# A change to a kernel

A Trainium2 kernel in Tile for eight cores. Each change is traced through the code before it is run; then its result is given, and at the end why.

## The inputs

From the reference program:

~~~python
kernel_name = 'mk_conv_attn_hybrid_d2_conv_nchw1024_r4_29b6e8'
~~~

The reference program's inputs, by name, type and shape, before any split over the cores:

~~~text
x: bfloat16 [16, 256, 14, 14]
L0_conv_w1: bfloat16 [64, 256, 1, 1]
L0_conv_b1: bfloat16 [64]
L0_conv_g1: bfloat16 [64]
L0_conv_be1: bfloat16 [64]
L0_conv_w2: bfloat16 [64, 64, 3, 3]
L0_conv_b2: bfloat16 [64]
L0_conv_g2: bfloat16 [64]
L0_conv_be2: bfloat16 [64]
L0_conv_w3: bfloat16 [256, 64, 1, 1]
L0_conv_b3: bfloat16 [256]
L0_conv_g3: bfloat16 [256]
L0_conv_be3: bfloat16 [256]
L0_conv_residual_scale: bfloat16 [1]
L1_attn_w_qkv: bfloat16 [256, 768]
L1_attn_w_out: bfloat16 [256, 256]
L1_attn_b_out: bfloat16 [256]
L1_ffn_gate_w: bfloat16 [256, 8]
L1_ffn_gate_b: bfloat16 [8]
L1_ffn_w1: bfloat16 [8, 256, 1024]
L1_ffn_b1: bfloat16 [8, 1024]
L1_ffn_w2: bfloat16 [8, 1024, 256]
L1_ffn_b2: bfloat16 [8, 256]
~~~

## The kernel

This version passes the check below. Parts that the changes do not touch are left out, as marked.

~~~python
import contextlib
from concourse import bass, mybir
from concourse.kernels.custom_comms.operand import get_peer_info
from concourse.libnrt import PhysicalAddress, logical_to_physical_core_id
ACT = mybir.ActivationFunctionType
ALU = mybir.AluOpType
AX = mybir.AxisListType
F32 = mybir.dt.float32
BF = mybir.dt.bfloat16
GROUPS = [list(range(8))]
CAP, XCAP = 128, 64
def input_shard_spec():
    return {"x": (("core_a", "core_b", "hbm"), None, None, None)}
def kernel(tc, ins, outs):
    nc = tc.nc
    out = outs[0]
    V, S, T, G = nc.vector, nc.scalar, nc.tensor, nc.gpsimd
    with tc.sbuf_pool(name="const", bufs=1) as cp, tc.sbuf_pool(name="act", bufs=1) as ap_, \
            tc.sbuf_pool(name="ffn", bufs=4) as fp, \
            contextlib.ExitStack() as stages:
        psB = stages.enter_context(tc.psum_pool(name="psB", bufs=4))
        stage = stages.enter_context(contextlib.ExitStack())
        psA = stage.enter_context(tc.psum_pool(name="psA", bufs=4))
        def psum(name, dt=F32):
            pool = psB if name[:2] in ("y1", "y2", "y3", "tp", "hq", "yp") else psA
            return pool.tile([128, 512 if dt == F32 else 1024], dt, name=name, tag="w")
        def sb(shape, dt, name):
            return ap_.tile(shape, dt, name=name)
        def after(inst, *others):
            for o in others:
                tc.add_manual_dep(inst.ins, o.ins.name, mybir.DependencyInfo(
                    mybir.DependencyClass.NoSync, mybir.DependencyReason.SCHED_ONLY), reason="order on the engine")
            return inst
        ident = cp.tile([128, 128], BF, name="ident")
        G.memset(ident[:], 1.0)
        G.affine_select(out=ident[:], in_=ident[:], compare_op=ALU.is_equal, fill=0.0,
                        base=0, pattern=[[-1, 128]], channel_multiplier=1)
        ident2 = cp.tile([64, 2, 64], BF, name="ident2")
        G.memset(ident2[:], 1.0)
        G.affine_select(out=ident2[:], in_=ident2[:], compare_op=ALU.is_equal, fill=0.0,
                        base=0, pattern=[[0, 2], [-1, 64]], channel_multiplier=1)
        id2 = ident2[:].rearrange("p a b -> p (a b)")
        def keep_warm(n, behind, to, start=False, cols=240):
            for _ in range(n):
                behind = after(T.matmul(to, ident[:], wqkv[:, 0, 0:cols], start=start, stop=True, skip_group_check=True), behind)
        w1n = cp.tile([64, 256], BF, name="w1n")
        nc.sync.dma_start(out=w1n[:], in_=ins["L0_conv_w1"][:].rearrange("o i a b -> o (i a b)"))
        x_sb = cp.tile([128, 2, 2, 196], BF, name="x_sb")
        for b, eng in enumerate((nc.scalar, nc.sync)):
            eng.dma_start(out=x_sb[:, b].rearrange("p j n -> p (j n)"),
                          in_=ins["x"][b].rearrange("(p j) h w -> p (j h w)", j=2))
        w2n = cp.tile([64, 2, 576], BF, name="w2n")
        nc.sync.dma_start(out=w2n[:], in_=ins["L0_conv_w2"][:].rearrange("o i a b -> o (i a b)").unsqueeze(1).to_broadcast([64, 2, 576]))
        rsb = cp.tile([128, 1], BF, name="rsb")
        nc.scalar.dma_start(out=rsb[:], in_=ins["L0_conv_residual_scale"][:].unsqueeze(0).to_broadcast([128, 1]))
        NP = 4
        prow = cp.tile([NP, 2, 64], BF, name="prow")
        for i, n, eng in ((0, "g1", nc.sync), (1, "be1", G), (2, "g2", nc.sync), (3, "be2", G)):
            eng.dma_start(out=prow[i:i + 1], in_=ins["L0_conv_" + n][:].unsqueeze(0).unsqueeze(1).to_broadcast([1, 2, 64]))
        wout = cp.tile([128, 2, 256], BF, name="wout")
        nc.sync.dma_start(out=wout[:], in_=ins["L1_attn_w_out"][:].rearrange("(c p) d -> p c d", p=128))
        gwb = cp.tile([128, 2, 8], BF, name="gwb")
        nc.sync.dma_start(out=gwb[:], in_=ins["L1_ffn_gate_w"][:].rearrange("(p j) e -> p j e", j=2))
        gbb = cp.tile([1, 8], BF, name="gbb")
        nc.sync.dma_start(out=gbb[:], in_=ins["L1_ffn_gate_b"][:].unsqueeze(0))
        colb = cp.tile([128, 3, 2], BF, name="colb")
        w3n = cp.tile([128, 2, 2, 64], BF, name="w3n")
        nc.sync.dma_start(out=w3n[:], in_=ins["L0_conv_w3"][:].rearrange("(m j) i a b -> m j (i a b)", j=2).unsqueeze(2).to_broadcast([128, 2, 2, 64]))
        for i, n in enumerate(["L0_conv_g3", "L0_conv_be3", "L1_attn_b_out"]):
            nc.sync.dma_start(out=colb[:, i, :], in_=ins[n][:].rearrange("(p j) -> p j", j=2))
        wqkv = cp.tile([128, 2, 768], BF, name="wqkv")
        nc.sync.dma_start(out=wqkv[:], in_=ins["L1_attn_w_qkv"][:].rearrange("(p j) f -> p j f", j=2))
        bo = cp.tile([1, 256], BF, name="bo")
        nc.sync.dma_start(out=bo[:], in_=ins["L1_attn_b_out"][:].unsqueeze(0))
        b1row = cp.tile([64, 128], BF, name="b1row")
        nc.sync.dma_start(out=b1row[:], in_=ins["L1_ffn_b1"][:].rearrange("e (c p) -> (e c) p", p=128))
        b2sb = cp.tile([8, 256], BF, name="b2sb")
        nc.sync.dma_start(out=b2sb[:], in_=ins["L1_ffn_b2"][:])
        eps = cp.tile([128, 1], F32, name="eps")
        V.memset(eps[:], 1e-5)
        ones = cp.tile([128, 128], BF, name="ones")
        V.memset(ones[:], 1.0 / 256)
        every = sb([128, 8, 784], BF, "every")
        hp = sb([128, 2, 16, 16], BF, "hp")
        V.memset(hp[:], 0.0)
        sp = cp.tile([128, 1], F32, name="sp")
        warm = cp.tile([128, 1], F32, name="warm")
        first = S.activation(out=warm[:], in_=eps[:], func=ACT.Softplus)
        soft = after(S.activation(out=sp[:], in_=rsb[:], func=ACT.Softplus), first)
        sqrt_in = after(S.activation(out=warm[:], in_=eps[:], func=ACT.Sqrt), soft)
        w1T = cp.tile([128, 2, 128], BF, name="w1T")
        pt = psum("pt1")
        for j in range(2):
            T.matmul(pt[:, j * 128:(j + 1) * 128], w1n[:].rearrange("o (p j) -> o j p", j=2)[:, j, :], id2, start=True, stop=True)
        V.tensor_copy(out=w1T[:].rearrange("p j o -> p (j o)"), in_=pt[:, 0:256])
        def exchange(mine, every):
            with tc.collective(replica_groups=GROUPS, shared_outs=[every[:]], sems=1) as cc:
                (recv,) = cc.sems
                inc = cc.remote_dma_broadcast_einops(every[:], mine[:], remote_sem=recv, repeat="R p f -> S p R f")
                cc.wait_inc(recv, inc, acquire=[every[:]])
        class BN:
            def __init__(self, k, name):
                self.k, self.name = k, name
                self.mine = sb([128, k, 2, 6], F32, name + "m")
                self.every = sb([128, 8, k * 12], F32, name + "e")
            def stats(self, i, b, y):
                self.last = V.bn_stats(out=self.mine[:, i, b, :], in_=y)
            def finish(self, gs, bes):
                k, name = self.k, self.name
                exchange(self.mine[:].rearrange("p k b s -> p (k b s)"), self.every)
# ... lines 111 to 129 left out
        par = cp.tile([128, NP], F32, name="par")
        pt4 = psum("pt4", BF)
        T.transpose(pt4[:, 0:NP], prow[:].rearrange("q a b -> q (a b)"), ident[0:NP, 0:NP])
        V.tensor_copy(out=par[:], in_=pt4[:, 0:NP])
        w2T = cp.tile([128, 9, 128], BF, name="w2T")
# ... lines 135 to 143 left out
        w3T = cp.tile([128, 2, 128], BF, name="w3T")
# ... lines 145 to 147 left out
        A, B = bn1.finish(par[:, 0:1], par[:, 1:2])
        after(bn1.root, w2act)
        def relu_split(ys, A, B, his, name):
            us = [sb([128, 196], F32, f"{name}{b}") for b in range(2)]
            prev = V.tensor_scalar(out=us[0][:], in0=ys[0][:, 0:196], scalar1=A[:], scalar2=B[:], op0=ALU.mult, op1=ALU.add)
            act = S.activation(out=us[1][:], in_=ys[1][:, 0:196], func=ACT.Identity, bias=B[:], scale=A[:])
            for u, hi in zip(us, his):
                uv = u[:].rearrange("p (h w) -> p h w", h=14)
                a = after(V.tensor_scalar(out=hi, in0=uv, scalar1=0.0, scalar2=None, op0=ALU.max), prev)
                prev = after(V.scalar_tensor_tensor(out=hi[64:128], in0=uv[64:128], scalar=0.0, in1=hi[64:128], op0=ALU.max, op1=ALU.subtract), a)
            return act
        def late(inst):
            tc.add_manual_dep(inst.ins, bn1.done.ins.name, mybir.DependencyInfo(
                mybir.DependencyClass.Sync, mybir.DependencyReason.DATA), reason="after the first exchange")
# ... lines 162 to 169 left out
        one_r = cp.tile([128, 128], BF, name="one_r")
        late(G.memset(one_r[:], 1.0))
        woutA = cp.tile([128, 2, 272], BF, name="woutA")
        for j in range(2):
            after(S.copy(out=woutA[:, :, j * 136:j * 136 + 128], in_=wout[:].rearrange("p c (m j) -> p j c m", j=2)[:, j]), u1a)
        identG = cp.tile([128, 2, 136], BF, name="identG")
# ... lines 176 to 178 left out
        after(S.copy(out=w3T[:].rearrange("p j o -> p (j o)"), in_=pt3[:, 0:256]), u1a)
        col = cp.tile([128, 2, 2], F32, name="col")
        after(V.tensor_scalar(out=col[:].rearrange("p a j -> p (a j)"), in0=colb[:, 0:2].rearrange("p a j -> p (a j)"), scalar1=sp[:],
                              scalar2=None, op0=ALU.mult), bn2.last)
        A, B = bn2.finish(par[:, 2:3], par[:, 3:4])
# ... lines 184 to 196 left out
        woutT = cp.tile([128, 2, 2, 128], BF, name="woutT")
        after(S.copy(out=woutT[:].rearrange("p j c i -> p (j c i)"), in_=wtp[:, 0:512]), u2a)
        wgp = psum("wgp")
        for c in range(2):
            for j in range(2):
                T.matmul(wgp[:, c * 8:(c + 1) * 8], woutT[:, j, c, :], gwb[:, j, :], start=j == 0, stop=j == 1)
        for j in range(2):
            T.matmul(wgp[0:98, 16:24], one_r[:, 0:98], gwb[:, j, :], start=j == 0, stop=j == 1)
        T.matmul(wgp[0:98, 24:32], one_r[0:1, 0:98], gbb[:], start=True, stop=True)
        for j in range(2):
            T.matmul(wgp[0:1, 32:40], colb[:, 2, j:j + 1], gwb[:, j, :], start=j == 0, stop=j == 1)
        wgf = cp.tile([128, 2, 8], F32, name="wgf")
        sgb = cp.tile([98, 2, 8], F32, name="sgb")
        bgf = cp.tile([1, 8], F32, name="bgf")
        bor = cp.tile([1, 272], BF, name="bor")
        after(V.tensor_copy(out=wgf[:].rearrange("p c e -> p (c e)"), in_=wgp[:, 0:16]), bn3.last)
        after(V.tensor_copy(out=sgb[:].rearrange("p c e -> p (c e)"), in_=wgp[0:98, 16:32]), bn3.last)
        after(V.tensor_copy(out=bgf[:], in_=wgp[0:1, 32:40]), bn3.last)
        for j in range(2):
            late(G.tensor_copy(out=bor[:, j * 136:j * 136 + 128], in_=bo[:].rearrange("o (m j) -> o j m", j=2)[:, j]))
        V.tensor_copy(out=bor[:, 128:136], in_=bgf[:])
        V.tensor_tensor(out=bor[:, 264:272], in0=bgf[:], in1=bor[:, 128:136], op=ALU.subtract)
        V.tensor_copy(out=woutA[:, :, 128:136], in_=wgf[:])
        V.tensor_tensor(out=woutA[:, :, 264:272], in0=wgf[:], in1=woutA[:, :, 128:136], op=ALU.subtract)
        b1c = cp.tile([128, 64], F32, name="b1c")
        pt5 = psum("pt5", BF)
        T.transpose(pt5[:, 0:64], b1row[:], ident[0:64, 0:64])
        S.copy(out=b1c[:], in_=pt5[:, 0:64])
        b2A = cp.tile([8, 2, 128], BF, name="b2A")
        late(G.tensor_copy(out=b2A[:], in_=b2sb[:].rearrange("e (m j) -> e j m", j=2)))
        mask = cp.tile([128, 8, 16], F32, name="mask")
        late(G.memset(mask[:], 1.0))
        late(G.affine_select(out=mask[:], in_=mask[:], compare_op=ALU.is_ge, fill=0.0,
                            base=0, pattern=[[-16, 8], [0, 16]], channel_multiplier=1))
        late(G.affine_select(out=mask[:], in_=mask[:], compare_op=ALU.is_ge, fill=0.0,
                            base=15, pattern=[[16, 8], [0, 16]], channel_multiplier=-1))
        upper = cp.tile([98, 98], BF, name="upper")
        late(G.memset(upper[:], 1.0))
        late(G.affine_select(out=upper[:], in_=upper[:], compare_op=ALU.is_ge, fill=0.0, base=0, pattern=[[1, 98]], channel_multiplier=-1))
        iota = cp.tile([128, CAP + XCAP], BF, name="iota")
        etie = cp.tile([128, 8], F32, name="etie")
        late(G.iota(etie[:], pattern=[[1, 8]], base=0, channel_multiplier=0, allow_small_or_imprecise_dtypes=True))
        late(G.tensor_scalar(out=etie[:], in0=etie[:], scalar1=1.0 / 16, scalar2=None, op0=ALU.mult))
        late(G.iota(iota[:], pattern=[[1, CAP + XCAP]], base=1, channel_multiplier=0, allow_small_or_imprecise_dtypes=True))
        late(G.memset(every[:], 0.0))
        A, B = bn3.finish(col[:, 0], col[:, 1])
        tu = sb([128, 2, 2, 196], F32, "tu")
        t1h = sb([128, 2, 2, 196], BF, "t1h")
        t1l = sb([128, 2, 2, 196], BF, "t1l")
        z = sb([128, 2, 2, 196], BF, "z")
        last = None
        tp = [psum(f"tp{i}") for i in range(4)]
        zero = cp.tile([1, 272], BF, name="zero")
        V.memset(zero[:], 0.0)
        for i in range(4):
            mm = T.matmul(tp[i][0:98, 0:272], one_r[0:1, 0:98], zero[:], start=True, stop=True)
            if i == 1:
                keep_warm(10, mm, tp[1][:, 272:512])
        idle = tp[3][:, 272:512]
        chan = lambda i: tp[i][0:98, 0:272].rearrange("p (j m) -> p j m", j=2)[:, :, 0:128]
        xb = sb([128, 2, 196], F32, "xb")
        yb = sb([128, 2, 196], F32, "yb")
        for j in range(2):
            V.tensor_scalar(out=xb[:, j], in0=x_sb[:, 0, j], scalar1=B[:, j:j + 1], scalar2=None, op0=ALU.add)
            S.activation(out=yb[:, j], in_=y3[1][:, j * 196:(j + 1) * 196], func=ACT.Identity, scale=A[:, j:j + 1], bias=B[:, j:j + 1])
        for j in range(2):
            V.scalar_tensor_tensor(out=tu[:, 0, j], in0=y3[0][:, j * 196:(j + 1) * 196], scalar=A[:, j:j + 1], in1=xb[:, j], op0=ALU.mult, op1=ALU.add)
        V.tensor_tensor(out=tu[:, 1], in0=yb[:], in1=x_sb[:, 1], op=ALU.add)
# ... lines 265 to 273 left out
        keep_warm(8, mm, psum("dm")[:, 0:240], True)
        def norms(src, bs_, mv, rs, nm, name):
            for k, t in enumerate(src):
                V.bn_stats(out=bs_[:, k, :], in_=t)
                V.bn_aggr(out=mv[:, k, :], in_=bs_[:, k, :])
            root = S.activation(out=rs[:, :, 0], in_=mv[:, :, 1], func=ACT.Sqrt, bias=eps[0:98])
            V.reciprocal(out=rs[:], in_=rs[:])
            V.scalar_tensor_tensor(out=nm[:], in0=mv[:, :, 0:1], scalar=-1.0, in1=rs[:], op0=ALU.mult, op1=ALU.mult)
            return root
        bs_, mv, rs, nm = ([sb([98, 2, n], F32, f"{x}1{b}") for b in range(2)] for x, n in (("bs", 6), ("mv", 2), ("rs", 1), ("nm", 1)))
        zt1 = [sb([98, 2, 256], BF, f"zt1{b}") for b in range(2)]
        chain, root = [], [None, None]
        def step(inst):
            if chain:
                after(inst, chain[-1])
            chain.append(inst)
        def stat(i):
            step(V.bn_stats(out=bs_[i // 2][:, i % 2, :], in_=chan(i)))
        def aggr(i):
            step(V.bn_aggr(out=mv[i // 2][:, i % 2, :], in_=bs_[i // 2][:, i % 2, :]))
            if i % 2:
                root[i // 2] = S.activation(out=rs[i // 2][:, :, 0], in_=mv[i // 2][:, :, 1], func=ACT.Sqrt, bias=eps[0:98])
        def scales(b):
            step(V.reciprocal(out=rs[b][:], in_=rs[b][:]))
            step(V.scalar_tensor_tensor(out=nm[b][:], in0=mv[b][:, :, 0:1], scalar=-1.0, in1=rs[b][:], op0=ALU.mult, op1=ALU.mult))
        def apply(b):
            zv = zt1[b][:].rearrange("p s (j m) -> p s j m", j=2)
            root.append(S.activation(out=zv[:, 0], in_=chan(2 * b), func=ACT.Identity, scale=rs[b][:, 0, :], bias=nm[b][:, 0, :]))
            step(V.tensor_scalar(out=zv[:, 1], in0=chan(2 * b + 1), scalar1=rs[b][:, 1, :], scalar2=nm[b][:, 1, :], op0=ALU.mult, op1=ALU.add))
        def flip(b):
            zp = psum("zp", BF)
            for s in range(2):
                for j in range(2):
                    T.transpose(zp[:, j * 196 + s * 98:j * 196 + (s + 1) * 98], zt1[b][:, s, j * 128:(j + 1) * 128], ident[0:98, 0:98])
            step(V.tensor_copy(out=z[:, b].rearrange("p j n -> p (j n)"), in_=zp[:, 0:392]))
        stat(0), stat(1), aggr(0), aggr(1), stat(2), scales(0), stat(3), aggr(2), aggr(3), apply(0), scales(1), apply(1), flip(0), flip(1)
        root = root[-1]
        w1s = [cp.tile([128, 2, 1024], BF, name=f"w1s{e}") for e in range(8)]
        w2s = [cp.tile([128, 8, 256], BF, name=f"w2s{e}") for e in range(8)]
        for e in range(8):
            d1 = nc.sync.dma_start(out=w1s[e][:], in_=ins["L1_ffn_w1"][e].rearrange("(p j) f -> p j f", j=2))
            d2 = nc.sync.dma_start(out=w2s[e][:], in_=ins["L1_ffn_w2"][e].rearrange("(c p) d -> p c d", p=128))
            for d in (d1, d2):
                tc.add_manual_dep(d.ins, last.ins.name, mybir.DependencyInfo(
                    mybir.DependencyClass.Sync, mybir.DependencyReason.DATA), reason="after the exchanges")
        after(S.activation(out=warm[:], in_=eps[:], func=ACT.Exp), root)
        oT = sb([128, 2, 392], BF, "oT")
        R = range(2)
# ... lines 322 to 380 left out
        stage.close()
        pacc = stages.enter_context(tc.psum_pool(name="acc", bufs=1, reuse_waits="tile"))
        psA = stages.enter_context(tc.psum_pool(name="psC", bufs=2, reuse_waits="tile"))
        acc = [pacc.tile([128, 512], F32, name=f"acc{b}") for b in range(2)]
        for b in range(2):
# ... lines 386 to 395 left out
        bs_, mv, rs, nm = sb([98, 4, 6], F32, "bs2"), sb([98, 4, 2], F32, "mv2"), sb([98, 4, 1], F32, "rs2"), sb([98, 4, 1], F32, "nm2")
        bc = lambda t: t.to_broadcast([98, 4, 8])
        bc4 = lambda t: t.unsqueeze(1).to_broadcast([98, 4, 8])
        le = sb([98, 4, 8], F32, "le")
        root2 = norms([chan(i) for i in range(4)], bs_, mv, rs, nm, "n2")
        lc = sb([98, 4, 8], F32, "lc")
        V.scalar_tensor_tensor(out=lc[:], in0=bc(mv[:, :, 0:1]), scalar=-1.0, in1=bc4(sgb[:, 0, :]), op0=ALU.mult, op1=ALU.mult)
        for i in range(4):
            V.tensor_tensor(out=le[:, i], in0=lc[:, i], in1=tp[i][0:98, 128:136], op=ALU.add)
            V.tensor_tensor(out=le[:, i], in0=le[:, i], in1=tp[i][0:98, 264:272], op=ALU.add)
        V.tensor_tensor(out=le[:], in0=le[:], in1=bc(rs[:]), op=ALU.mult)
        V.tensor_tensor(out=le[:], in0=le[:], in1=bc4(sgb[:, 1, :]), op=ALU.add)
        m8 = sb([98, 4, 8], F32, "m8")
        for i in range(4):
            V.max(out=m8[:, i, :], in_=le[:, i, :])
        msk = sb([98, 4, 8], BF, "msk")
        V.tensor_tensor(out=msk[:], in0=le[:], in1=bc(m8[:, :, 1:2]), op=ALU.is_ge)
        with tc.manual_schedule(engines={mybir.EngineType.PE}):
            pp = psum("pp")
            T.matmul(pp[0:98, 0:32], upper[:], msk[:].rearrange("p i e -> p (i e)"), start=True, stop=False)
            for i in range(3):
                T.matmul(pp[0:98, (i + 1) * 8:32], one_r[0:98, 0:98], msk[:, i:i + 1, :].to_broadcast([98, 3 - i, 8]), start=False, stop=i == 2)
            pos = sb([98, 4, 8], F32, "pos")
            V.tensor_tensor(out=pos[:], in0=pp[0:98, 0:32].rearrange("p (i e) -> p i e", e=8), in1=msk[:], op=ALU.mult)
            for i in range(4):
                counts = T.matmul(cn[:, 0:8], one_r[0:98, 0:128], msk[:, i, :], start=i == 0, stop=i == 3)
            keep_warm(4, counts, acc[1][:, 392:512], cols=120)
            zt = sb([98, 4, 256], BF, "zt")
            for i in range(4):
                S.activation(out=zt[:, i, :].rearrange("p (j m) -> p j m", j=2), in_=chan(i), func=ACT.Identity, scale=rs[:, i, :], bias=nm[:, i, :])
                if i == 0:
                    after(S.activation(out=warm[:], in_=eps[:], func=ACT.Gelu), root2)
            P = [sb([98, 4, CAP], BF, f"P{e}") for e in range(8)]
            def select(e, eng):
                for i in range(4):
                    inst = eng.tensor_scalar(out=P[e][:, i, :], in0=iota[0:98, 0:CAP], scalar1=pos[:, i, e:e + 1], scalar2=None, op0=ALU.is_equal)
                return inst
            chosen = select(0, V)
            cnt = sb([128, 8], F32, "cnt")
            after(V.tensor_tensor(out=cnt[:], in0=cn[:, 0:8], in1=etie[:], op=ALU.add), chosen)
            for e in range(1, 8):
                select(e, G)
            comb = sb([98, 4, 8], BF, "comb")
            combT = sb([8, 392], BF, "combT")
            def fullest():
                top, oh = sb([128, 8], F32, "top"), sb([128, 8], F32, "oh")
                after(V.max(out=top[:], in_=cnt[:]), copies[2])
                full = sb([128, 8], mybir.dt.uint32, "full")
                V.max_index(out=full[:], in_max=top[:], in_values=cnt[:])
                more, over = sb([1, 2], mybir.dt.int32, "more"), sb([1, 10], F32, "over")
                V.tensor_scalar(out=over[:, 0:8], in0=cnt[0:1], scalar1=CAP + 0.75, scalar2=None, op0=ALU.is_ge)
                V.tensor_reduce(out=over[:, 8:9], in_=over[:, 0:8], axis=AX.X, op=ALU.add)
                V.tensor_copy(out=more[:, 1:2], in_=over[:, 8:9])
                V.scalar_tensor_tensor(out=more[:, 0:1], in0=top[0:1, 1:2], scalar=float(XCAP), in1=top[0:1, 0:1], op0=ALU.add, op1=ALU.max)
                w1s.append(cp.tile([128, 2, 1024], BF, name="w1x"))
                w2s.append(cp.tile([128, 8, 256], BF, name="w2x"))
                fx = nc.sync.value_load(full[0:1, 0:1], min_val=0, max_val=7)
                nc.sync.dma_start(out=w1s[8][:], in_=ins["L1_ffn_w1"][bass.ds(fx, 1)].rearrange("o (p j) f -> p (o j) f", j=2))
                nc.sync.dma_start(out=w2s[8][:], in_=ins["L1_ffn_w2"][bass.ds(fx, 1)].rearrange("o (c p) d -> p (o c) d", p=128))
                V.tensor_scalar(out=oh[:], in0=cnt[:], scalar1=top[:, 0:1], scalar2=None, op0=ALU.is_ge)
                b1v = b1c[:].rearrange("p (e f) -> p f e", f=8)
                def choose(out, values, one, tmp, op):
                    V.tensor_tensor(out=tmp[:], in0=values, in1=one.unsqueeze(1).to_broadcast(list(tmp.shape)), op=ALU.mult)
                    V.tensor_reduce(out=out, in_=tmp[:], axis=AX.X, op=op)
                pick, posx, combx = sb([98, 4, 8], F32, "pick"), sb([98, 4], F32, "posx"), sb([98, 4, 1], BF, "combx")
                pickc, b1p, b1x = sb([98, 4, 8], BF, "pickc"), sb([128, 8, 8], F32, "b1p"), sb([128, 8], F32, "b1x")
                choose(posx[:], pos[:], oh[0:98], pick, ALU.max)
                choose(combx[:, :, 0], comb[:], oh[0:98], pickc, ALU.max)
                choose(b1x[:], b1v, oh[:], b1p, ALU.add)
                P.append(sb([98, 4, XCAP], BF, "Px"))
                for i in range(4):
                    G.tensor_scalar(out=P[8][:, i, :], in0=iota[0:98, CAP:CAP + XCAP], scalar1=posx[:, i:i + 1], scalar2=None, op0=ALU.is_equal)
                return b1v, choose, top, oh, full, more, pick, posx, combx, b1p, b1x
            caps = [CAP] * 8 + [XCAP]
            bias1 = lambda e, F: b1c[:, e * 8 + F:e * 8 + F + 1] if e < 8 else b1x[:, F:F + 1]
            weight = lambda e, i: comb[:, i, e:e + 1] if e < 8 else combx[:, i, :]
            hs, cts, ys, copies, inorder = {}, {}, {}, {}, {}
            def gather(e):
                gx, n = psum("gx"), caps[e]
                for j in range(2):
                    for i in range(4):
                        inorder[e] = T.matmul(gx[:, j * n:(j + 1) * n], zt[:, i, j * 128:(j + 1) * 128], P[e][:, i, :], start=i == 0, stop=i == 3)
                xg = fp.tile([128, 2, n], BF, name=f"xg{n}", bufs=3)
                copies[e] = V.tensor_copy(out=xg[:].rearrange("p j n -> p (j n)"), in_=gx[:, 0:2 * n])
                return xg
            def up(e, xg):
                n = caps[e]
                h = hs[e] = fp.tile([128, 8, n], BF, name=f"h{n}", bufs=3)
                for f4 in range(2):
                    hq = psum("hq")
                    for f in range(4):
                        F = f4 * 4 + f
                        for j in range(2):
                            T.matmul(hq[:, f * n:(f + 1) * n], w1s[e][:, j, F * 128:(F + 1) * 128], xg[:, j, :], start=j == 0, stop=j == 1)
                    for f in range(4):
                        F = f4 * 4 + f
                        S.activation(out=h[:, F, :], in_=hq[:, f * n:(f + 1) * n], func=ACT.Gelu, bias=bias1(e, F))
            def back(e):
                ct, n = psum("ct", BF), caps[e]
                for i in range(4):
                    T.transpose(ct[0:n, i * 98:(i + 1) * 98], P[e][:, i, :], ident[0:98, 0:98])
                c = cts[e] = fp.tile([128, 392], BF, name="cts", bufs=3)
                V.tensor_copy(out=c[0:n], in_=ct[0:n, 0:392])
            def down(e):
                yp, n = psum("yp"), caps[e]
                for i in range(4):
                    T.matmul(yp[0:n, 256:257], P[e][:, i, :], weight(e, i), start=i == 0, stop=i == 3)
                for f in range(8):
                    T.matmul(yp[0:n, 0:256], hs[e][:, f, :], w2s[e][:, f, :], start=f == 0, stop=f == 7)
                y = ys[e] = fp.tile([128, 2, 128], BF, name="y", bufs=3)
                for j in (slice(0, 1), slice(1, 2)) if e == 8 else (slice(0, 2),):
                    V.tensor_scalar(out=y[0:n, j], in0=yp[0:n, 0:256].rearrange("p (m j) -> p j m", j=2)[:, j], scalar1=yp[0:n, 256:257],
                                    scalar2=None, op0=ALU.mult)
            def scatter(e):
                n = caps[e]
                for b in range(2):
                    for j in range(2):
                        T.matmul(acc[b][:, j * 196:(j + 1) * 196], ys[e][0:n, j, :], cts[e][0:n, b * 196:(b + 1) * 196],
                                 start=False, stop=True, skip_group_check=True)
            xgs = {0: gather(0)}
            keep_warm(6, inorder[0], acc[1][:, 392:512], cols=120)
            after(V.tensor_tensor(out=le[:], in0=le[:], in1=bc(m8[:, :, 0:1]), op=ALU.subtract), copies[0])
            S.activation(out=le[:], in_=le[:], func=ACT.Tanh, scale=0.5)
            den = sb([98, 4, 8], F32, "den")
            V.tensor_scalar(out=den[:], in0=le[:], scalar1=-1.0, scalar2=1.0, op0=ALU.mult, op1=ALU.add)
            V.reciprocal(out=den[:], in_=den[:])
            V.scalar_tensor_tensor(out=le[:], in0=le[:], scalar=1.0, in1=den[:], op0=ALU.add, op1=ALU.mult)
            Sm = sb([98, 4, 2], F32, "Sm")
            V.tensor_reduce(out=Sm[:, :, 0], in_=le[:], axis=AX.X, op=ALU.add)
            V.tensor_tensor(out=le[:], in0=le[:], in1=msk[:], op=ALU.mult)
            V.tensor_reduce(out=Sm[:, :, 1], in_=le[:], axis=AX.X, op=ALU.add)
            V.scalar_tensor_tensor(out=Sm[:, :, 0], in0=Sm[:, :, 0], scalar=1e-9, in1=Sm[:, :, 1], op0=ALU.mult, op1=ALU.add)
            V.reciprocal(out=Sm[:, :, 0], in_=Sm[:, :, 0])
            V.tensor_tensor(out=comb[:], in0=le[:], in1=bc(Sm[:, :, 0:1]), op=ALU.mult)
            for e in range(11):
                if e < 9:
                    up(e, xgs.pop(e))
                    if e < 8:
                        xgs[e + 1] = gather(e + 1)
                    back(e)
                    if e == 0:
                        keep_warm(6, inorder[1], acc[1][:, 392:512], cols=120)
                if e == 1:
                    b1v, choose, top, oh, full, more, pick, posx, combx, b1p, b1x = fullest()
                if 2 <= e <= 8:
                    scatter(e - 2)
                if e == 2:
                    ctp = psum("ctp", BF)
                    for i in range(4):
                        T.transpose(ctp[0:8, i * 98:(i + 1) * 98], comb[:, i, :], ident[0:98, 0:98])
                    V.tensor_copy(out=combT[:], in_=ctp[0:8, 0:392])
                if e == 3:
                    for b in range(2):
                        for j in range(2):
                            T.matmul(acc[b][:, j * 196:(j + 1) * 196], b2A[:, j, :], combT[:, b * 196:(b + 1) * 196],
                                     start=False, stop=True, skip_group_check=True)
                if 1 <= e <= 9:
                    down(e - 1)
                if e >= 9:
                    scatter(e - 2)
                if e == 9:
                    left = nc.values_load(more[0:1, 0:1], min_val=0, max_val=1000)
        with tc.If(left > CAP + XCAP):
            thr, wr = sb([98, 8], F32, "thr"), sb([98, 4, 8], F32, "wr")
            V.tensor_scalar(out=thr[:], in0=oh[0:98], scalar1=float(XCAP), scalar2=CAP + 0.5, op0=ALU.mult, op1=ALU.add)
            V.tensor_tensor(out=wr[:], in0=pos[:], in1=bc4(thr[:]), op=ALU.is_ge)
            V.tensor_tensor(out=wr[:], in0=wr[:], in1=comb[:], op=ALU.mult)
            zb, rest = sb([128, 2, 392], BF, "zb"), sb([98, 4, 256], F32, "rest")
            V.memset(rest[:], 0.0)
            for j in range(2):
                zq = psum("hq_z", BF)
                for i in range(4):
                    T.transpose(zq[:, i * 98:(i + 1) * 98], zt[:, i, j * 128:(j + 1) * 128], ident[0:98, 0:98])
                V.tensor_copy(out=zb[:, j], in_=zq[:, 0:392])
            hd, wx = sb([128, 8, 392], BF, "hd"), sb([98, 4], F32, "wx")
            rounds = nc.values_load(more[0:1, 1:2], min_val=0, max_val=8)
            with tc.For_i(0, rounds) as r:
                fr = nc.sync.value_load(full[0:1, bass.ds(r, 1)], min_val=0, max_val=7)
                nc.sync.dma_start(out=w1s[8][:], in_=ins["L1_ffn_w1"][bass.ds(fr, 1)].rearrange("o (p j) f -> p (o j) f", j=2))
                nc.sync.dma_start(out=w2s[8][:], in_=ins["L1_ffn_w2"][bass.ds(fr, 1)].rearrange("o (c p) d -> p (o c) d", p=128))
                V.tensor_scalar(out=oh[:], in0=cnt[:], scalar1=top[:, bass.ds(r, 1)], scalar2=None, op0=ALU.is_equal)
                choose(b1x[:], b1v, oh[:], b1p, ALU.add)
                choose(wx[:], wr[:], oh[0:98], pick, ALU.max)
                for F in range(8):
                    hq = psum("hq_r")
                    for j in range(2):
                        T.matmul(hq[:, 0:392], w1s[8][:, j, F * 128:(F + 1) * 128], zb[:, j], start=j == 0, stop=j == 1)
                    S.activation(out=hd[:, F], in_=hq[:, 0:392], func=ACT.Gelu, bias=b1x[:, F:F + 1])
                for i in range(4):
                    yq = psum("yp_r")
                    for F in range(8):
                        T.matmul(yq[0:98, 0:256], hd[:, F, i * 98:(i + 1) * 98], w2s[8][:, F, :], start=F == 0, stop=F == 7)
                    V.scalar_tensor_tensor(out=rest[:, i], in0=yq[0:98, 0:256], scalar=wx[:, i:i + 1], in1=rest[:, i], op0=ALU.mult, op1=ALU.add)
            restb = sb([98, 4, 256], BF, "restb")
            V.tensor_copy(out=restb[:], in_=rest[:])
            for j in range(2):
                for i in range(4):
                    T.matmul(acc[i // 2][:, j * 196 + i % 2 * 98:j * 196 + (i % 2 + 1) * 98], restb[:, i].rearrange("t (m j) -> t j m", j=2)[:, j], ident[0:98, 0:98],
                             start=False, stop=True, skip_group_check=True)
        res = sb([128, 2, 2, 196], BF, "res")
        for b, copy in enumerate((V.tensor_copy, S.copy)):
            copy(out=res[:, b].rearrange("p j n -> p (j n)"), in_=acc[b][:, 0:392])
        flat, ev = res[:].rearrange("p b j n -> p b (j n)"), every[:].rearrange("p r (b f) -> p r b f", b=2)
        groups = [(b, slice(h * 64, (h + 1) * 64)) for b in range(2) for h in range(2)]
        with tc.collective(replica_groups=GROUPS, shared_outs=[every[:]], sems=4) as cc:
            for arm in tc.SwitchCoreId([mybir.EngineType.Pool]):
                rank = arm.logical % 8
# ... lines 603 to 607 left out
                for sem, (b, h) in zip(cc.sems, groups):
                    if rank:
                        to = get_peer_info(arm.pa, chip[0])
                        cc.remote_dma(ev[h, rank, b, :], flat[h, b, :], remote_sem=sem, pid=to.peer_pid, routing_id=to.peer_routing_id,
                                      dma_engine_mask=to.peer_dma_mask)
                    else:
                        cc.wait_inc(sem, total, acquire=[ev[h, :, b, :]])
        ov = out[:].rearrange("(r b) (p j) h w -> b p r (j h w)", b=2, j=2)
# ... lines 616 to 620 left out
~~~

## The check

Each version is built for the chip and then run in the instruction-level simulator with its race detector on. The run must end, and the outputs must be finite and agree with the reference within bounds. A version can fail by a data race, a semaphore race, a deadlock, NaN or inf, wrong values, a read of memory that it has not written, or a refusal by the build. The simulator fills memory that was never written with NaN and refuses most reads of bytes that still belong to an earlier tile. Tile gives a tile its slot at its first write; tiles of one tag take their slots in the order in which the code first writes them, while other ready work may be reordered; a deadlock over slots is found when the kernel is built.

## Change 1, to the kernel above

~~~diff
--- before.py
+++ after.py
@@ -16,7 +16,7 @@
     out = outs[0]
     V, S, T, G = nc.vector, nc.scalar, nc.tensor, nc.gpsimd
     with tc.sbuf_pool(name="const", bufs=1) as cp, tc.sbuf_pool(name="act", bufs=1) as ap_, \
-            tc.sbuf_pool(name="ffn", bufs=4) as fp, \
+            tc.sbuf_pool(name="ffn", bufs=4) as fp, tc.tile_pool(name="rows", bufs=1, space=bass.MemoryType.DRAM) as dp, \
             contextlib.ExitStack() as stages:
         psB = stages.enter_context(tc.psum_pool(name="psB", bufs=4))
         stage = stages.enter_context(contextlib.ExitStack())
@@ -74,8 +74,9 @@
         nc.sync.dma_start(out=bo[:], in_=ins["L1_attn_b_out"][:].unsqueeze(0))
         b1row = cp.tile([64, 128], BF, name="b1row")
         nc.sync.dma_start(out=b1row[:], in_=ins["L1_ffn_b1"][:].rearrange("e (c p) -> (e c) p", p=128))
-        b2sb = cp.tile([8, 256], BF, name="b2sb")
-        nc.sync.dma_start(out=b2sb[:], in_=ins["L1_ffn_b2"][:])
+        b2B = cp.tile([128, 9, 256], BF, name="b2B")
+        nc.sync.dma_start(out=b2B[:, 0:8].rearrange("p e d -> p (e d)"),
+                          in_=ins["L1_ffn_b2"][:].rearrange("e d -> (e d)").unsqueeze(0).to_broadcast([128, 2048]))
         eps = cp.tile([128, 1], F32, name="eps")
         V.memset(eps[:], 1e-5)
         ones = cp.tile([128, 128], BF, name="ones")
@@ -222,8 +223,6 @@
         pt5 = psum("pt5", BF)
         T.transpose(pt5[:, 0:64], b1row[:], ident[0:64, 0:64])
         S.copy(out=b1c[:], in_=pt5[:, 0:64])
-        b2A = cp.tile([8, 2, 128], BF, name="b2A")
-        late(G.tensor_copy(out=b2A[:], in_=b2sb[:].rearrange("e (m j) -> e j m", j=2)))
         mask = cp.tile([128, 8, 16], F32, name="mask")
         late(G.memset(mask[:], 1.0))
         late(G.affine_select(out=mask[:], in_=mask[:], compare_op=ALU.is_ge, fill=0.0,
@@ -233,6 +232,8 @@
         upper = cp.tile([98, 98], BF, name="upper")
         late(G.memset(upper[:], 1.0))
         late(G.affine_select(out=upper[:], in_=upper[:], compare_op=ALU.is_ge, fill=0.0, base=0, pattern=[[1, 98]], channel_multiplier=-1))
+        slot = cp.tile([128, 1], F32, name="slot")
+        late(G.iota(slot[:], pattern=[[0, 1]], base=1, channel_multiplier=1, allow_small_or_imprecise_dtypes=True))
         iota = cp.tile([128, CAP + XCAP], BF, name="iota")
         etie = cp.tile([128, 8], F32, name="etie")
         late(G.iota(etie[:], pattern=[[1, 8]], base=0, channel_multiplier=0, allow_small_or_imprecise_dtypes=True))
@@ -422,9 +423,23 @@
             keep_warm(4, counts, acc[1][:, 392:512], cols=120)
             zt = sb([98, 4, 256], BF, "zt")
             for i in range(4):
-                S.activation(out=zt[:, i, :].rearrange("p (j m) -> p j m", j=2), in_=chan(i), func=ACT.Identity, scale=rs[:, i, :], bias=nm[:, i, :])
+                ztl = S.activation(out=zt[:, i, :].rearrange("p (j m) -> p j m", j=2), in_=chan(i), func=ACT.Identity, scale=rs[:, i, :], bias=nm[:, i, :])
                 if i == 0:
                     after(S.activation(out=warm[:], in_=eps[:], func=ACT.Gelu), root2)
+            posb = sb([98, 4, 8], BF, "posb")
+            rowT = [sb([8, 392], BF, f"rowT{k}") for k in range(2)]
+            rowD = [dp.tile([8, 392], BF, name=f"rowD{k}") for k in range(2)]
+            rowB = [sb([128, 8, 392], BF, f"rowB{k}") for k in range(2)]
+            def spread_rows(k, values, name):
+                tq = psum(name, BF)
+                for i in range(4):
+                    T.transpose(tq[0:8, i * 98:(i + 1) * 98], values[:, i, :], ident[0:98, 0:98])
+                done = V.tensor_copy(out=rowT[k][:], in_=tq[0:8, 0:392])
+                nc.sync.dma_start(out=rowD[k][:], in_=rowT[k][:])
+                for h in range(2):
+                    nc.sync.dma_start(out=rowB[k][:, 4 * h:4 * h + 4].rearrange("p e n -> p (e n)"),
+                                      in_=rowD[k][4 * h:4 * h + 4].rearrange("e n -> (e n)").unsqueeze(0).to_broadcast([128, 4 * 392]))
+                return done
             P = [sb([98, 4, CAP], BF, f"P{e}") for e in range(8)]
             def select(e, eng):
                 for i in range(4):
@@ -433,10 +448,11 @@
             chosen = select(0, V)
             cnt = sb([128, 8], F32, "cnt")
             after(V.tensor_tensor(out=cnt[:], in0=cn[:, 0:8], in1=etie[:], op=ALU.add), chosen)
+            posi = after(S.copy(out=posb[:], in_=pos[:]), ztl)
             for e in range(1, 8):
                 select(e, G)
             comb = sb([98, 4, 8], BF, "comb")
-            combT = sb([8, 392], BF, "combT")
+            Pw = [sb([98, 4, XCAP], BF, "Pxw")]
             def fullest():
                 top, oh = sb([128, 8], F32, "top"), sb([128, 8], F32, "oh")
                 after(V.max(out=top[:], in_=cnt[:]), copies[2])
@@ -452,23 +468,24 @@
                 fx = nc.sync.value_load(full[0:1, 0:1], min_val=0, max_val=7)
                 nc.sync.dma_start(out=w1s[8][:], in_=ins["L1_ffn_w1"][bass.ds(fx, 1)].rearrange("o (p j) f -> p (o j) f", j=2))
                 nc.sync.dma_start(out=w2s[8][:], in_=ins["L1_ffn_w2"][bass.ds(fx, 1)].rearrange("o (c p) d -> p (o c) d", p=128))
+                nc.sync.dma_start(out=b2B[:, 8], in_=ins["L1_ffn_b2"][bass.ds(fx, 1)].to_broadcast([128, 256]))
                 V.tensor_scalar(out=oh[:], in0=cnt[:], scalar1=top[:, 0:1], scalar2=None, op0=ALU.is_ge)
                 b1v = b1c[:].rearrange("p (e f) -> p f e", f=8)
                 def choose(out, values, one, tmp, op):
                     V.tensor_tensor(out=tmp[:], in0=values, in1=one.unsqueeze(1).to_broadcast(list(tmp.shape)), op=ALU.mult)
                     V.tensor_reduce(out=out, in_=tmp[:], axis=AX.X, op=op)
-                pick, posx, combx = sb([98, 4, 8], F32, "pick"), sb([98, 4], F32, "posx"), sb([98, 4, 1], BF, "combx")
-                pickc, b1p, b1x = sb([98, 4, 8], BF, "pickc"), sb([128, 8, 8], F32, "b1p"), sb([128, 8], F32, "b1x")
+                pick, posx, combx = sb([98, 4, 8], F32, "pick"), sb([98, 4], F32, "posx"), sb([98, 4, 1], F32, "combx")
+                pickc, b1p, b1x = sb([98, 4, 8], F32, "pickc"), sb([128, 8, 8], F32, "b1p"), sb([128, 8], F32, "b1x")
                 choose(posx[:], pos[:], oh[0:98], pick, ALU.max)
                 choose(combx[:, :, 0], comb[:], oh[0:98], pickc, ALU.max)
                 choose(b1x[:], b1v, oh[:], b1p, ALU.add)
                 P.append(sb([98, 4, XCAP], BF, "Px"))
                 for i in range(4):
                     G.tensor_scalar(out=P[8][:, i, :], in0=iota[0:98, CAP:CAP + XCAP], scalar1=posx[:, i:i + 1], scalar2=None, op0=ALU.is_equal)
+                G.tensor_scalar(out=Pw[0][:, i, :], in0=P[8][:, i, :], scalar1=combx[:, i, :], scalar2=None, op0=ALU.mult)
                 return b1v, choose, top, oh, full, more, pick, posx, combx, b1p, b1x
             caps = [CAP] * 8 + [XCAP]
             bias1 = lambda e, F: b1c[:, e * 8 + F:e * 8 + F + 1] if e < 8 else b1x[:, F:F + 1]
-            weight = lambda e, i: comb[:, i, e:e + 1] if e < 8 else combx[:, i, :]
             hs, cts, ys, copies, inorder = {}, {}, {}, {}, {}
             def gather(e):
                 gx, n = psum("gx"), caps[e]
@@ -491,21 +508,22 @@
                         F = f4 * 4 + f
                         S.activation(out=h[:, F, :], in_=hq[:, f * n:(f + 1) * n], func=ACT.Gelu, bias=bias1(e, F))
             def back(e):
+                c = cts[e] = fp.tile([128, 392], BF, name="cts", bufs=3)
+                if e < 8:
+                    V.scalar_tensor_tensor(out=c[:], in0=rowB[0][:, e], scalar=slot[:], in1=rowB[1][:, e], op0=ALU.is_equal, op1=ALU.mult)
+                    return
                 ct, n = psum("ct", BF), caps[e]
                 for i in range(4):
-                    T.transpose(ct[0:n, i * 98:(i + 1) * 98], P[e][:, i, :], ident[0:98, 0:98])
-                c = cts[e] = fp.tile([128, 392], BF, name="cts", bufs=3)
+                    T.transpose(ct[0:n, i * 98:(i + 1) * 98], Pw[0][:, i, :], ident[0:98, 0:98])
                 V.tensor_copy(out=c[0:n], in_=ct[0:n, 0:392])
             def down(e):
                 yp, n = psum("yp"), caps[e]
-                for i in range(4):
-                    T.matmul(yp[0:n, 256:257], P[e][:, i, :], weight(e, i), start=i == 0, stop=i == 3)
                 for f in range(8):
                     T.matmul(yp[0:n, 0:256], hs[e][:, f, :], w2s[e][:, f, :], start=f == 0, stop=f == 7)
-                y = ys[e] = fp.tile([128, 2, 128], BF, name="y", bufs=3)
+                y = ys[e] = fp.tile([128, 2, 128], BF, name="y", bufs=4)
                 for j in (slice(0, 1), slice(1, 2)) if e == 8 else (slice(0, 2),):
-                    V.tensor_scalar(out=y[0:n, j], in0=yp[0:n, 0:256].rearrange("p (m j) -> p j m", j=2)[:, j], scalar1=yp[0:n, 256:257],
-                                    scalar2=None, op0=ALU.mult)
+                    V.tensor_tensor(out=y[0:n, j], in0=yp[0:n, 0:256].rearrange("p (m j) -> p j m", j=2)[:, j],
+                                    in1=b2B[0:n, e].rearrange("p (m j) -> p j m", j=2)[:, j], op=ALU.add)
             def scatter(e):
                 n = caps[e]
                 for b in range(2):
@@ -513,6 +531,7 @@
                         T.matmul(acc[b][:, j * 196:(j + 1) * 196], ys[e][0:n, j, :], cts[e][0:n, b * 196:(b + 1) * 196],
                                  start=False, stop=True, skip_group_check=True)
             xgs = {0: gather(0)}
+            spread_rows(0, posb, "pt_p")
             keep_warm(6, inorder[0], acc[1][:, 392:512], cols=120)
             after(V.tensor_tensor(out=le[:], in0=le[:], in1=bc(m8[:, :, 0:1]), op=ALU.subtract), copies[0])
             S.activation(out=le[:], in_=le[:], func=ACT.Tanh, scale=0.5)
@@ -532,27 +551,26 @@
                     up(e, xgs.pop(e))
                     if e < 8:
                         xgs[e + 1] = gather(e + 1)
-                    back(e)
+                    if e >= 2:
+                        back(e - 2)
                     if e == 0:
                         keep_warm(6, inorder[1], acc[1][:, 392:512], cols=120)
                 if e == 1:
                     b1v, choose, top, oh, full, more, pick, posx, combx, b1p, b1x = fullest()
-                if 2 <= e <= 8:
-                    scatter(e - 2)
-                if e == 2:
-                    ctp = psum("ctp", BF)
-                    for i in range(4):
-                        T.transpose(ctp[0:8, i * 98:(i + 1) * 98], comb[:, i, :], ident[0:98, 0:98])
-                    V.tensor_copy(out=combT[:], in_=ctp[0:8, 0:392])
-                if e == 3:
-                    for b in range(2):
-                        for j in range(2):
-                            T.matmul(acc[b][:, j * 196:(j + 1) * 196], b2A[:, j, :], combT[:, b * 196:(b + 1) * 196],
-                                     start=False, stop=True, skip_group_check=True)
+                if e == 1:
+                    spread_rows(1, comb, "pt_c")
+                if 3 <= e <= 8:
+                    scatter(e - 3)
+                if e == 8:
+                    back(8)
                 if 1 <= e <= 9:
                     down(e - 1)
-                if e >= 9:
-                    scatter(e - 2)
+                if e == 9:
+                    back(7)
+                    scatter(6)
+                    scatter(7)
+                if e == 10:
+                    scatter(8)
                 if e == 9:
                     left = nc.values_load(more[0:1, 0:1], min_val=0, max_val=1000)
         with tc.If(left > CAP + XCAP):
@@ -567,12 +585,13 @@
                 for i in range(4):
                     T.transpose(zq[:, i * 98:(i + 1) * 98], zt[:, i, j * 128:(j + 1) * 128], ident[0:98, 0:98])
                 V.tensor_copy(out=zb[:, j], in_=zq[:, 0:392])
-            hd, wx = sb([128, 8, 392], BF, "hd"), sb([98, 4], F32, "wx")
+            hd, wx, yb2 = rowB[0], sb([98, 4], F32, "wx"), sb([98, 256], F32, "yb2")
             rounds = nc.values_load(more[0:1, 1:2], min_val=0, max_val=8)
             with tc.For_i(0, rounds) as r:
                 fr = nc.sync.value_load(full[0:1, bass.ds(r, 1)], min_val=0, max_val=7)
                 nc.sync.dma_start(out=w1s[8][:], in_=ins["L1_ffn_w1"][bass.ds(fr, 1)].rearrange("o (p j) f -> p (o j) f", j=2))
                 nc.sync.dma_start(out=w2s[8][:], in_=ins["L1_ffn_w2"][bass.ds(fr, 1)].rearrange("o (c p) d -> p (o c) d", p=128))
+                nc.sync.dma_start(out=b2B[:, 8], in_=ins["L1_ffn_b2"][bass.ds(fr, 1)].to_broadcast([128, 256]))
                 V.tensor_scalar(out=oh[:], in0=cnt[:], scalar1=top[:, bass.ds(r, 1)], scalar2=None, op0=ALU.is_equal)
                 choose(b1x[:], b1v, oh[:], b1p, ALU.add)
                 choose(wx[:], wr[:], oh[0:98], pick, ALU.max)
@@ -585,7 +604,8 @@
                     yq = psum("yp_r")
                     for F in range(8):
                         T.matmul(yq[0:98, 0:256], hd[:, F, i * 98:(i + 1) * 98], w2s[8][:, F, :], start=F == 0, stop=F == 7)
-                    V.scalar_tensor_tensor(out=rest[:, i], in0=yq[0:98, 0:256], scalar=wx[:, i:i + 1], in1=rest[:, i], op0=ALU.mult, op1=ALU.add)
+                    V.tensor_tensor(out=yb2[:], in0=yq[0:98, 0:256], in1=b2B[0:98, 8], op=ALU.add)
+                    V.scalar_tensor_tensor(out=rest[:, i], in0=yb2[:], scalar=wx[:, i:i + 1], in1=rest[:, i], op0=ALU.mult, op1=ALU.add)
             restb = sb([98, 4, 256], BF, "restb")
             V.tensor_copy(out=restb[:], in_=rest[:])
             for j in range(2):
~~~

### Trace

1. Hunks in order.
   - A DRAM pool `dp` (bufs=1) opens.
   - `b2sb`/`b2A` give way to `b2B` [128, 9, 256]; entries 0..7 are loaded by one broadcast DMA.
   - `slot` [128, 1] F32 is an iota, 1..128 by partition.
   - `ztl` names the last `zt` activation.
   - `posb`, `rowT`, `rowD`, `rowB` and `spread_rows` are new; a "w" PSUM tile of psC is taken per call.
   - `posi` copies `pos` to bf16. `combT` goes; `Pw` holds one tile "Pxw" [98, 4, 64].
   - `fullest` loads `b2B[:, 8]`, makes `combx` and `pickc` F32, and adds a write to `Pw[0]`.
   - `back` is built from `rowB` for e < 8 and from `Pw[0]` for e = 8.
   - `down` drops the weight column and adds `b2B`; "y" gets 4 bufs.
   - The loop shifts `back` and `scatter`; the fallback uses `rowB[0]` as `hd` and adds `b2B[:, 8]` through `yb2`.

2. `b2B`: is every entry written before its read? Entries 0..7 come from the sync DMA (2048 elements, 8 × 256). Entry 8 comes from `nc.sync.dma_start(out=b2B[:, 8], in_=ins["L1_ffn_b2"][bass.ds(fx, 1)].to_broadcast([128, 256]))`, traced at e=1, before `down(8)` at e=9. Source and destination are both 256 wide. Tile orders the read behind the DMA.

3. `spread_rows(0, posb, "pt_p")`: `posb` is written by `S.copy(out=posb[:], in_=pos[:])`, traced earlier. The four transposes take [98, 8] to [8, 98] in columns i*98, filling 0..391 of a 1024-column bf16 tile, which is one 2 KiB bank. The PSUM write is bf16 by transpose, unit step, even count 98, starts at 196-byte multiples, all divisible by 4. That keeps the pair rule for 2-byte transposes stated in the Trainium skill's "PSUM — Partial Sum Buffer". `rowT` is copied whole, `rowD` is written whole (8 × 392), and two DMAs of 4 rows each fill `rowB[k]` 0..3 and 4..7. The DMA reading `rowD` follows the one writing it through a tracked tile dependency, so issue order alone is not relied upon.

4. Does bf16 `pos` lose exactness? Positions reach at most 392; integers to 256 are exact and larger ones round to even values of at least 256. `slot` covers 1..128, so no false match arises. A token not chosen has pos 0, which matches no slot.

5. `back(e)` for e < 8: `in0=rowB[0][:, e], scalar=slot[:], in1=rowB[1][:, e]`. Shapes are [128, 392] each, the scalar is F32 [128, 1], and all start at partition 0, so there is no quadrant difference. `rowB[1]` is filled by `spread_rows(1, comb, "pt_c")` at e=1; the first `back(0)` is at e=2. `comb` is written before the loop. Entry (slot, token) is the token's weight, so the scatter yields weight × (y + b2), replacing the earlier separate b2 product.

6. Slots of "cts" (3).
   - e=2 writes 0; e=3 writes 1, then scatters 0; e=4 writes 2, scatters 1.
   - e=8 writes 6 with 5 live, scatters 5, then writes 8: live 6 and 8.
   - e=9 writes 7: live 6, 8, 7, exactly three; then 6 and 7 are scattered, and 8 at e=10.

   No write needs a slot whose release comes later.

7. Slots of "y" (4). e=1 writes 0, e=2 writes 1, e=3 scatters 0 then writes 2. At e=8 `scatter(5)` precedes `down(7)`: live 6, 7. At e=9 `down(8)` gives 6, 7, 8. Each scatter has its `ys` and `cts`: `scatter(0)` at e=3 has y from e=1 and cts from e=2; `scatter(7)` at e=9 has y from e=8 and cts from just above. No cycle.

8. `down`: the operands are `yp` in PSUM and `b2B` in SBUF, so there is only one PSUM input, as VectorE allows. `rearrange("p (m j) -> p j m", j=2)[:, j]` gives matching shapes on both. For e=8, n=64 and entry 8 is used.

9. `Pw[0]`: which bytes are written before `back(8)`? The lines are
   `for i in range(4):`
   `    G.tensor_scalar(out=P[8][:, i, :], ...)`
   and then, one indentation out,
   `G.tensor_scalar(out=Pw[0][:, i, :], in0=P[8][:, i, :], scalar1=combx[:, i, :], ...)`.
   The second statement stands at the loop header's level. Python keeps i at 3 after the loop, so it is traced once: `Pw[0][:, 3, :]` alone is written. The operands themselves are legal: SBUF only, and `combx` is F32.

10. Does another line fill blocks 0..2? `Pw = [sb([98, 4, XCAP], BF, "Pxw")]` only allocates, and the one writer printed is that of step 9; the name is created in this change, inside the printed region. No memset touches it.

11. The reader: at e=8, `back(8)` runs `T.transpose(ct[0:n, i * 98:(i + 1) * 98], Pw[0][:, i, :], ident[0:98, 0:98])` for i = 0, 1, 2, 3. i=0 reads 98 partitions × 64 elements never written; i=1 and i=2 likewise; only i=3 is good. This branch is unconditional, with no `tc.If` around it. The bytes hold the NaN fill. They would travel into `c[0:64]` columns 0..293, then through `scatter(8)` into `acc[0]` wholly and half of `acc[1]`, so an undetected read would end as NaN in the output.

12. Remaining places. The fallback `hd = rowB[0]` has shape [128, 8, 392], as the old `hd`, and its last reader `back(7)` precedes the block. `yb2` is written before its read each trip, and takes one PSUM input. `dp` tiles have distinct names. The SBUF total cannot be counted from the printed lines.

13. Weighing: the slot counts, row spreading and bias move all close. The one fault is the write of `Pw[0]` placed outside its loop; it is met on every schedule and for every input, at the transposes of `back(8)`. The forecast is a read of never-written memory; NaN in the output is the later effect of the same read, and would be the other way to report it.

Verdict before the run: it reads memory that it has not written, or goes out of bounds (chance of passing: 3 in 100).

### Result

The version produced NaN or inf.

~~~text
concourse.bass_interp.WorkerFailure: Worker process crashed during simulation: 1 (exit code 1), 2 (exit code 1), 3 (exit code 1), 4 (exit code 1), 5 (exit code 1), 6 (exit code 1), 7 (exit code 1), 8 (exit code 1)
Worker 1 raised bass_rust.NonfiniteError: ct_1339 has 18816 nan elements, 75%
(The other workers' errors are in this exception's `raised`, and on stderr.)
~~~

## Trying a fix

Steps 9 to 11 found this fault. The message names `ct_1339` with 18816 nan elements, 75%: the `ct` of `back(8)` has 64 × 392 = 25088 elements, and blocks 0 to 2 hold 64 × 294 = 18816. The scaling must run for all four `i`.

~~~diff
--- before.py
+++ after.py
@@ -483,5 +483,5 @@
                 for i in range(4):
                     G.tensor_scalar(out=P[8][:, i, :], in0=iota[0:98, CAP:CAP + XCAP], scalar1=posx[:, i:i + 1], scalar2=None, op0=ALU.is_equal)
-                G.tensor_scalar(out=Pw[0][:, i, :], in0=P[8][:, i, :], scalar1=combx[:, i, :], scalar2=None, op0=ALU.mult)
+                    G.tensor_scalar(out=Pw[0][:, i, :], in0=P[8][:, i, :], scalar1=combx[:, i, :], scalar2=None, op0=ALU.mult)
                 return b1v, choose, top, oh, full, more, pick, posx, combx, b1p, b1x
             caps = [CAP] * 8 + [XCAP]
~~~

Indented into the loop, the multiply writes all four blocks of `Pw[0]`, each after its own block of `P[8]`, so `back(8)` reads 392 finite columns. No tile, slot or semaphore is added, and three small Pool instructions are new. Both Pool operands start at partition 0. What remains is a second fault hidden by the NaN, such as wrong values from the moved bias or a race at the DRAM rows; the trace's other counts close, so passing is likely. Chance of passing: 88 in 100.

The patched version passed the check.

The run confirms that `ct` of `back(8)` is now finite and that the eight-core check passes; the patched version was not run on a chip. The patch cures the fault: the missing writes exist, and nothing of the change is given up. It adds three Pool instructions and no manual order. No printed line shows whether the inputs entered `tc.If(left > CAP + XCAP)`, so the fallback's edits are not proven by this pass.

## Why change 1 failed

The rule, from the check's text and the code, is that every byte whose value is used must have been written; never-written memory holds NaN in the simulator. Before the change `back(8)` transposed `P[8]` itself, whose four blocks the loop writes, and the weight came in `down` through `weight(e, i)`, so no scaled copy existed to be left partly unwritten.

On a chip the printed code shows harm (not run): `scatter(8)` is unconditional and would weight `ys[8]` for tokens 0 to 293 with stale SBUF bytes. Even if those were zero, overflow tokens among them would lose their share.

The trace in hindsight. The trace had the right cause and the right lines, but its forecast missed the reported kind. Step 9 decided it, and step 11 followed it to the transposes.

Step 13 expected the report "a read of never-written memory", with "NaN in the output" as the other way. The run instead stopped on NaN already in `ct`, the transposes' result, before any output.

The slot counts of steps 6 and 7 hold when recounted. The patched version's pass agrees with them and with the row spreading and the bias in the main path. Step 12 left the SBUF total open because it rests on left-out lines; that the patched version built settles it.

To carry over. When a change adds a per-block write after a loop over those blocks, check its indentation: at the loop header's level Python traces it once, with the last index. Then compare the blocks written with the blocks its reader loops over.
